# A change to a kernel

A Trainium2 kernel in Tile for eight cores. Each change is traced through the code before it is run; then its result is given, and at the end why.

## The inputs

From the reference program:

~~~python
kernel_name = 'mk_perceiver_d1_seqx_r8_67f90d'
~~~

The reference program's inputs, by name, type and shape, before any split over the cores:

~~~text
x: bfloat16 [128, 32, 128]
ctx_1024: bfloat16 [128, 257, 128]
fside_SxS2_0: bfloat16 [32, 257]
L0_attn_Wq: bfloat16 [128, 128]
L0_attn_bq: bfloat16 [128]
L0_attn_Wk: bfloat16 [128, 128]
L0_attn_bk: bfloat16 [128]
L0_attn_Wv: bfloat16 [128, 128]
L0_attn_bv: bfloat16 [128]
L0_attn_Wo: bfloat16 [128, 128]
L0_attn_bo: bfloat16 [128]
L0_ffn_gate_w: bfloat16 [128, 8]
L0_ffn_w1: bfloat16 [8, 128, 256]
L0_ffn_b1: bfloat16 [8, 256]
L0_ffn_w2: bfloat16 [8, 256, 128]
L0_ffn_b2: bfloat16 [8, 128]
L0_ffn_ln_g: bfloat16 [8, 128]
L0_ffn_ln_b: bfloat16 [8, 128]
~~~

## The kernel

This version passes the check below. Parts that the changes do not touch are left out, as marked.

~~~python
# ... lines 1 to 4 stand in the diff
import concourse.tile as tile
from concourse import mybir
BF = mybir.dt.bfloat16
F32 = mybir.dt.float32
AF = mybir.ActivationFunctionType
ALU = mybir.AluOpType
AX = mybir.AxisListType
NB = 16
L = 32
S = 257
D = 128
H = 16
E = 8
NTB = 4
SCALE = 1.0 / float(np.sqrt(8.0))
def input_shard_spec():
    sh = ("core_a", "core_b", "hbm")
    return {"x": (sh, None, None), "ctx_1024": (sh, None, None)}
def _consts():
    p = np.arange(128)
    cols = {}
    cols["I"] = np.eye(128)
    blk8 = ((p[:, None] % 64) // 8 == np.arange(8)[None, :]).astype(np.float32)
    cols["blk8x"] = np.repeat(blk8[:, :, None], 32, axis=2).reshape(128, 256)
    blk4 = ((p[:, None] % 32) // 8 == np.arange(4)[None, :]).astype(np.float32)
    cols["blk4x"] = np.repeat(blk4[:, :, None], 32, axis=2).reshape(128, 128)
    cols["R4"] = (p[:, None] == 32 * np.arange(4)[None, :]).astype(np.float32)
    cols["ones"] = np.ones((128, 128))
    n_first = sum(v.shape[1] for v in cols.values())
    rep = np.zeros((128, 4, 4, 32))
    for b in range(4):
        for r in range(4):
            rep[32 * b + np.arange(32), b, r, np.arange(32)] = 1
    cols["Irep"] = rep.reshape(128, 512)
    n = np.arange(32)[None, :]
    m = (p % 32)[:, None]
    delta = (n - m).astype(np.float64)
    cols["decay"] = np.where(delta < 0, 0.0, np.maximum(delta, 1.0) ** -0.25)
    cols["maskV"] = (p[:, None] // 32 == (np.arange(32) // 8)[None, :]).astype(np.float32)
    cols["hsel"] = np.tile((p[:, None] // 32 == np.arange(4)[None, :]).astype(np.float32), (1, 16))
    cols["C"] = np.eye(128) - 1.0 / 128
    off, o = {}, 0
    arrs = []
    for k, v in cols.items():
        off[k] = (o, v.shape[1])
# ... lines 50 to 77 stand in the diff
            return K[0:n, o + lo:o + (w if hi is None else hi)]
        xs = cp.tile([128, NTB, D], BF, name="xs")
        V = cp.tile([128, NB, 2, D], BF, name="V")
        Vt = cp.tile([16, D], BF, name="Vt")
        Vz = cp.tile([128, NB, D], BF, name="Vz")
        fst = cp.tile([32, S], BF, name="fst")
        Wq = cp.tile([128, D], BF, name="Wq")
        Wk = cp.tile([128, D], BF, name="Wk")
        Wv = cp.tile([128, D], BF, name="Wv")
        Wo = cp.tile([128, D], BF, name="Wo")
        brow = cp.tile([128, 4, D], BF, name="brow")
        gw = cp.tile([128, E], BF, name="gw")
        w1 = cp.tile([128, E, 2 * D], BF, name="w1")
        b1 = cp.tile([128, E, 2 * D], BF, name="b1")
        w2 = cp.tile([128, E, 2, D], BF, name="w2")
        b2 = cp.tile([1, E, D], BF, name="b2")
        b2z = cp.tile([128, E, D], BF, name="b2z")
        lng = cp.tile([128, E, D], BF, name="lng")
        lnb = cp.tile([128, D], BF, name="lnb")
        wEb = cp.tile([128, NTB, 128], BF, name="wEb")
        ev.memset(Vz[:], 0.0)
        pw = cp.tile([128, E], F32, name="pw")
        eg.memset(pw[:], -0.5)
        xr = xflat.rearrange("(t p) d -> p t d", p=128)
        es_.dma_start(out=xs[:, 0], in_=xr[:, 0])
        ea.dma_start(out=K[:, 0:nfirst], in_=cdram[:, 0:nfirst])
        def load_ctx(eng, b0, b1_):
            eng.dma_start(
                out=V[:, b0:b1_, :, :],
                in_=ctx[b0:b1_, 0:256, :].rearrange("b (p c) d -> p b c d", c=2),
            )
        load_ctx(ea, 0, 2)
        load_ctx(es_, 2, 4)
        es_.dma_start(out=fst[:], in_=fs[:, :])
        es_.dma_start(out=Vt[:], in_=ctx[:, 256, :])
        es_.dma_start(out=xs[:, 1:], in_=xr[:, 1:])
        load_ctx(es_, 4, 8)
        load_ctx(es_, 8, 12)
        for j in range(4):
            es_.dma_start(out=Vz[32 * j:32 * j + 1, j:NB:4, :], in_=ctx[j:NB:4, 256, :].unsqueeze(0))
        load_ctx(es_, 12, 16)
        es_.dma_start(out=K[:, nfirst:], in_=cdram[:, nfirst:])
        es_.dma_start(out=Wq[:], in_=ins["L0_attn_Wq"][:, :])
        es_.dma_start(out=Wk[:], in_=ins["L0_attn_Wk"][:, :])
        es_.dma_start(out=Wv[:], in_=ins["L0_attn_Wv"][:, :])
        es_.dma_start(out=Wo[:], in_=ins["L0_attn_Wo"][:, :])
        es_.dma_start(out=gw[:], in_=ins["L0_ffn_gate_w"][:, :])
        es_.dma_start(out=w2[:], in_=ins["L0_ffn_w2"][:, :, :].rearrange("e (p c) d -> p e c d", c=2))
        es_.dma_start(out=b2[:], in_=ins["L0_ffn_b2"][:, :].unsqueeze(0))
        es_.dma_start(out=w1[:], in_=ins["L0_ffn_w1"][:, :, :].rearrange("e d f -> d e f"))
        es_.dma_start(out=lng[:], in_=ins["L0_ffn_ln_g"][:, :].partition_broadcast(128))
        I = k("I")
        ones = k("ones")
        scr = nc.dram_tensor("scr", [NTB, H, 128, 8], F32)
        If32 = cp.tile([128, 128], F32, name="If32")
        gwf = cp.tile([128, E], F32, name="gwf")
        x1 = cp.tile([128, NTB, D], F32, name="x1")
        x2 = cp.tile([128, NTB, D], F32, name="x2")
        xtT = cp.tile([128, NTB, D], BF, name="xtT")
        wE = cp.tile([128, NTB, E], F32, name="wE")
        wET = cp.tile([128, NTB, D], BF, name="wET")
        mT = cp.tile([128, 2, L], BF, name="mT")
        m256 = cp.tile([128, L], BF, name="m256")
        KT = cp.tile([128, NB, 2, 128], BF, name="KT")
        KTt = cp.tile([128, 16], BF, name="KTt")
        qT = cp.tile([128, NTB, 128], BF, name="qT")
        Qb = cp.tile([128, NB, 8, L], BF, name="Qb")
        w2c = cp.tile([128, E, 2, D], BF, name="w2c")
        VbX = cp.tile([128, NTB, 4, 4, 36], BF, name="VbX")
        osb = cp.tile([128, NTB, D], BF, name="osb")
        every = cp.tile([128, 8, NTB, D], BF, name="every")
        def psb(name, shape, dt_, tag):
            return pp.tile(shape, dt_, name=name, tag=tag, bufs={"s": 3, "nd": 3, "b": 2}[tag])
        def ln_stats(src, tag):
            st = wp.tile([128, 6], F32, name="st" + tag, tag="st" + tag)
            mv = wp.tile([128, 2], F32, name="mv" + tag, tag="mv" + tag)
            rs = wp.tile([128, 1], F32, name="rs" + tag, tag="rs" + tag)
            ev.bn_stats(st[:], src)
            ev.bn_aggr(mv[:], st[:])
            eg.tensor_scalar(rs[:], mv[:, 1:2], 1e-5, None, ALU.add)
            eg.tensor_tensor(rs[:], rs[:], pw[:, 0:1], ALU.pow)
# ... lines 159 to 162 left out
        def late_loads():
            for i, nme in enumerate(("bq", "bk", "bv", "bo")):
                es_.dma_start(out=brow[0:1, i, :], in_=ins["L0_attn_" + nme][:].unsqueeze(0))
            es_.dma_start(out=lnb[0:E, :], in_=ins["L0_ffn_ln_b"][:, :])
        Ets, EMts = {}, {}
        def q_stats(ts):
            n = len(ts)
            mv = wp.tile([128, 4, 2], F32, name="mvq%d" % ts[0], bufs=1)
            rs = wp.tile([128, 4], F32, name="rsq%d" % ts[0], bufs=1)
            for i, t in enumerate(ts):
                st = wp.tile([128, 6], F32, name="stq")
                ev.bn_stats(st[:], xs[:, t, :])
                ev.bn_aggr(mv[:, i, :], st[:])
            eg.tensor_scalar(rs[:, 0:n], mv[:, 0:n, 1], 1e-5, None, ALU.add)
            eg.tensor_tensor(rs[:, 0:n], rs[:, 0:n], pw[:, 0:n], ALU.pow)
            return [(t, mv[:, i, 0:1], rs[:, i:i + 1]) for i, t in enumerate(ts)]
        def q_norm(t, mean, rstd):
            xq = wp.tile([128, D], BF, name="xq", bufs=4)
            ev.tensor_scalar(xq[:], xs[:, t, :], mean, rstd, ALU.subtract, ALU.mult)
            return t, xq
        def q_build(t, xq, eng):
            pq = psb("pq", [128, 128], BF, "b")
            et.transpose(pq[:], xq[:], I)
            ev.tensor_copy(qT[:, t, :], pq[:])
            for jj in range(2):
                eng.tensor_tensor(
                    Qb[:, 4 * t + 2 * jj:4 * t + 2 * jj + 2, :, :],
                    qT[:, t, 64 * jj:64 * jj + 64].rearrange("p (b l) -> p b l", b=2).unsqueeze(2).to_broadcast([128, 2, 8, L]),
                    k("blk8x").rearrange("p (h l) -> p h l", h=8).unsqueeze(1).to_broadcast([128, 2, 8, L]),
                    ALU.mult,
                )
        def pre_k(t, j2):
            pk = psb("pk", [128, 2, 2, 128], BF, "nd")
            for jj in range(2):
                for c in range(2):
                    et.transpose(pk[:, jj, c, :], V[:, 4 * t + 2 * j2 + jj, c, :], I)
            (ea.copy if j2 == 0 else ev.tensor_copy)(KT[:, 4 * t + 2 * j2:4 * t + 2 * j2 + 2, :, :], pk[:])
        def masks():
            pm = psb("pm", [128, 2, L], BF, "b")
            for c in range(2):
                et.transpose(pm[:, c, :], fst[:, c:256:2], k("I", 0, 32, 32))
            ev.tensor_copy(mT[:], pm[:])
            pm2 = psb("pm2", [128, L], F32, "b")
            et.matmul(pm2[:], lhsT=fst[:, 256:257].to_broadcast([32, 128]), rhs=k("I", 0, 32, 32), start=True, stop=True)
            ev.tensor_copy(m256[:], pm2[:])
            pkt = psb("pkt", [128, 16], BF, "b")
            et.transpose(pkt[:], Vt[:], k("I", 0, 16, 16))
            ev.tensor_copy(KTt[:], pkt[:])
        def tail(t):
            Et = wp.tile([128, 2, 256], BF, name="Et")
            for r in range(2):
                rr = slice(64 * r, 64 * r + 64)
                pst = psb("pst", [128, 512], F32, "s")
                for j in range(4):
                    b = 4 * t + j
                    et.matmul(pst[32 * j:32 * j + 32, 0:256], lhsT=KTt[rr, b:b + 1].to_broadcast([64, 32]), rhs=Qb[rr, b, :, :],
                              start=True, stop=True, tile_position=(64 * r, 32 * j))
                ea.activation(Et[:, r, :], pst[:, 0:256], AF.Exp, scale=SCALE)
            EMt = wp.tile([128, 2, 256], BF, name="EMt")
            eg.tensor_tensor(
                EMt[:].rearrange("p r (h l) -> p (r h) l", h=8), Et[:].rearrange("p r (h l) -> p (r h) l", h=8),
                m256[:].unsqueeze(1).to_broadcast([128, H, L]), ALU.mult)
            Ets[t], EMts[t] = Et, EMt
        nmdn, nds, ExMs = {}, {}, {}
        def scores(b):
            Ex = bp.tile([128, 2, 2, 256], BF, name="Ex")
            EM = bp.tile([128, 2, 2, 256], BF, name="EM")
            pss = [psb("ps%d" % r, [128, 2, 256], F32, "s") for r in range(2)]
            for c in range(2):
                for r in range(2):
                    rr = slice(64 * r, 64 * r + 64)
                    et.matmul(pss[r][:, c, :], lhsT=KT[rr, b, c, :], rhs=Qb[rr, b, :, :], start=True, stop=True)
            for r in range(2):
                ea.activation(Ex[:, r], pss[r][:], AF.Exp, scale=SCALE)
                (eg if (b % 4 == 1 and r == 1) else ev).tensor_tensor(
                    EM[:, r].rearrange("p c (h l) -> p c h l", h=8),
                    Ex[:, r].rearrange("p c (h l) -> p c h l", h=8),
                    mT[:].unsqueeze(2).to_broadcast([128, 2, 8, L]), ALU.mult)
            ExMs[b] = (Ex, EM)
        def av(b):
            t, j = b // 4, b % 4
            jj = j % 2
            if jj == 0:
                nds[b // 2] = psb("nd", [128, 2, 2, 128], F32, "nd")
            nd = nds[b // 2]
# ... lines 248 to 253 stand in the diff
                        lh = slice(128 * (g % 2), 128 * (g % 2) + 128)
                        if s < 2:
                            rhs = (EM, Ex)[q][:, g // 2, s, lh]
                            lhsT = V[:, b, s, r] if q == 0 else ones[:, 0:32]
                        else:
                            rhs = (EMt, Et)[q][:, g // 2, lh]
                            lhsT = Vz[:, b, r] if q == 0 else k("R4", j, j + 1).to_broadcast([128, 32])
                        et.matmul(nd[r, jj, q, :], lhsT=lhsT, rhs=rhs, start=(s == 0), stop=(s == 2), tile_position=(0, 32 * g))
        def evac(t, j2):
            if j2 == 0:
                nm = wp.tile([128, 4, 4, L], BF, name="nm")
                dn = wp.tile([128, 4, 4, L], BF, name="dn")
                nmdn[t] = (nm, dn)
            nm, dn = nmdn[t]
            nd = nds.pop(2 * t + j2)
            blk = k("blk4x").rearrange("p (h l) -> p h l", h=4)
            ea.copy(
                dn[:, :, 2 * j2:2 * j2 + 2, :].rearrange("p h b l -> p b h l"),
                nd[:, :, 1, :].rearrange("p j (h l) -> p j h l", h=4))
            ev.tensor_tensor(
# ... lines 274 to 280 stand in the diff
                    for q in q_stats([1, 2, 3]):
                        qst[q[0]] = q
                elif b == 2:
                    for q in range(1, 4):
                        qst[q] = q_norm(*qst[q])
                elif b in (3, 5, 7):
                    q_build(*qst[(b - 1) // 2], eg)
                    if b == 3:
# ... lines 289 to 299 stand in the diff
                if t + 1 < NTB:
                    if j == 0:
# ... lines 302 to 312 stand in the diff
                et.matmul(po[:, 128 + h4:144:4], lhsT=dn[:, h4, :, :].rearrange("p b l -> p (b l)"), rhs=k("R4"), start=True, stop=True)
            for h4 in range(4):
                et.matmul(po[:, 0:128], lhsT=nm[:, h4, :, :].rearrange("p b l -> p (b l)"), rhs=I, start=(h4 == 0), stop=(h4 == 3))
            rd = wp.tile([128, H], F32, name="rd")
            ev.reciprocal(rd[:], po[:, 128:144])
            o1 = wp.tile([128, H, 8], F32, name="o1")
# ... lines 319 to 343 stand in the diff
                et.matmul(pqk[:, i, :], lhsT=brow[:, i, :], rhs=ones, start=False, stop=True)
            qk = wp.tile([128, 2, 128], BF, name="qk")
            ev.tensor_copy(qk[:], pqk[:])
            Kb = wp.tile([128, 4, 8, L], BF, name="Kb")
            for jh in range(2):
                (ev if jh == 0 or t == NTB - 1 else eg).tensor_tensor(
                    Kb[:, 2 * jh:2 * jh + 2],
                    qk[:, 1, 64 * jh:64 * jh + 64].rearrange("p (b l) -> p b l", b=2).unsqueeze(2).to_broadcast([128, 2, 8, L]),
                    k("blk8x").rearrange("p (h l) -> p h l", h=8).unsqueeze(1).to_broadcast([128, 2, 8, L]),
                    ALU.mult)
            pv = psb("pv", [128, 4, 128], F32, "b")
            for j in range(4):
                et.matmul(pv[:, j, :], lhsT=xnT[:, j, :, :].rearrange("p r l -> p (r l)"), rhs=Wv[:], start=True, stop=False)
                et.matmul(pv[:, j, :], lhsT=ones, rhs=brow[:, 2, :], start=False, stop=True)
# ... lines 358 to 364 stand in the diff
            for g2 in range(2):
                for j in range(4):
                    for r in range(2):
# ... lines 368 to 381 stand in the diff
                    et.matmul(pnd[32 * j:32 * j + 32, g, :], lhsT=ED[:, g, j, :], rhs=VbX[:, t, j, g, :], start=True, stop=True, tile_position=(0, 32 * j))
            rdb = wp.tile([128, 4, 4], F32, name="rdb")
            ev.reciprocal(rdb[:], pnd[:, :, 32:36])
            o2 = wp.tile([128, 4, 4, 8], BF, name="o2")
# ... lines 386 to 412 stand in the diff
            ev.tensor_copy(sc[:], pg[:])
            mx = wp.tile([128, 8], F32, name="mx")
            ev.max(mx[:], sc[:])
            dl = wp.tile([128, 1], F32, name="dl")
            ev.tensor_tensor(dl[:], mx[:, 0:1], mx[:, 1:2], ALU.subtract)
            th = wp.tile([128, 1], F32, name="th")
            ea.activation(th[:], dl[:], AF.Tanh, scale=0.5)
            a_ = wp.tile([128, 1], F32, name="a_")
            ev.tensor_scalar(a_[:], th[:], -0.5, 0.5, ALU.mult, ALU.add)
            m1 = wp.tile([128, E], F32, name="m1")
            ev.tensor_scalar(m1[:], sc[:], mx[:, 0:1], th[:], ALU.is_ge, ALU.mult)
            m2 = wp.tile([128, E], F32, name="m2")
# ... lines 425 to 436 stand in the diff
                for ee in range(2):
                    e = 2 * e2 + ee
                    for c in range(2):
# ... lines 440 to 446 stand in the diff
                pz = psb("pz", [128, 4, D], F32, "nd")
                et.matmul(pz[:], lhsT=xtT[:, t, :], rhs=k("C").unsqueeze(1).to_broadcast([128, 4, 128]), start=True, stop=False)
                et.matmul(pz[:], lhsT=ones, rhs=b2z[:, es, :], start=False, stop=False)
                for e4 in range(4):
                    e = 4 * hf + e4
                    for c in range(2):
                        et.matmul(pz[:, e4, :], lhsT=hT[:, e, c, :], rhs=w2c[:, e, c, :], start=False, stop=(e4 == 3 and c == 1))
                sq = wp.tile([128, 4, D], BF, name="sq")
# ... lines 455 to 498 stand in the diff
                inc = cc.remote_dma_broadcast_einops(every[:, :, t0:t1], osb[:, t0:t1, :], remote_sem=recv, repeat="R p t d -> S p R t d")
# ... lines 500 to 544 stand in the diff
~~~

## The check

Each version is built for the chip and then run in the instruction-level simulator with its race detector on. The run must end, and the outputs must be finite and agree with the reference within bounds. A version can fail by a data race, a semaphore race, a deadlock, NaN or inf, wrong values, a read of memory that it has not written, or a refusal by the build. The simulator fills memory that was never written with NaN and refuses most reads of bytes that still belong to an earlier tile. Tile gives a tile its slot at its first write; tiles of one tag take their slots in the order in which the code first writes them, while other ready work may be reordered; a deadlock over slots is found when the kernel is built.

## Change 1, to the kernel above

~~~diff
--- before.py
+++ after.py
@@ -1,4 +1,3 @@
-import heapq
 import numpy as np
 import ml_dtypes
 import concourse.bass as bass
@@ -50,28 +49,268 @@
         o += v.shape[1]
         arrs.append(v.astype(np.float32))
     return np.concatenate(arrs, axis=1).astype(ml_dtypes.bfloat16), off, n_first
-class Pin:
-    def __init__(self, tc, eng, name, on):
-        self.tc, self.eng, self.name, self.on = tc, eng, name, on
+SLOT_LAT = {"vector": 0.14, "scalar": 0.2, "gpsimd": 0.08, "tensor": 0.2}
+TB_BIAS = 6.0
+class Recorder:
+    def __init__(self, tc):
+        self.tc, self.ops, self.tiles, self.tb, self.cut = tc, [], {}, 0, True
+    def split(self):
+        self.cut = True
+    def add(self, eng, calls, dur, lat, reads, writes, kind=None):
+        self.ops.append(dict(eng=eng, calls=calls, dur=dur, lat=lat, reads=reads, writes=writes, tb=self.tb, kind=kind, pin=True))
+    def barrier_op(self, eng, fn, reads):
+        self.split()
+        self.add(eng, [fn], 0.3, 3.0, [region(r) for r in reads], [], "send")
+    def record(self, name, eng, attr, args, kw):
+        aps = [(i, v) for i, v in list(enumerate(args)) + list(kw.items()) if hasattr(v, "ap") and hasattr(v, "tensor")]
+        outs = [v for i, v in aps if i in ("out", 0) or i == "accum_out"]
+        ins = [v for i, v in aps if not (i in ("out", 0) or i == "accum_out")]
+        f = getattr(eng, attr)
+        call = lambda: f(*args, **kw)
+        reads, writes = [region(v) for v in ins], [region(v) for v in outs]
+        if name == "tensor" and attr == "matmul" and not kw.get("start", True):
+            reads = reads + writes
+        dur, lat = cost(name, attr, args, kw, outs, ins)
+        kind = None
+        if name == "scalar" and attr == "activation":
+            fn = str(args[2])
+            kind = "exp" if "Exp" in fn else "gelu" if "Gelu" in fn else None
+        if name == "tensor" and not self.cut and self.ops and self.ops[-1]["eng"] == "tensor":
+            o = self.ops[-1]
+            o["calls"].append(call)
+            o["dur"] += dur
+            o["reads"] += reads
+            o["writes"] += writes
+        else:
+            self.add(name, [call], dur + (0.1 if name == "tensor" else 0.0), lat, reads, writes, kind)
+        self.cut = False
+    def schedule(self):
+        ops = self.ops
+        n = len(ops)
+        preds = [set() for _ in range(n)]
+        hist = {}
+        touch = {}
+        last_exp, last_dma = [], {}
+        for i, o in enumerate(ops):
+            for regs, wr in ((o["reads"], False), (o["writes"], True)):
+                for r in regs:
+                    for (j, r2, w2) in hist.get(r[0], ()):
+                        if j != i and (wr or w2) and overlap(r, r2):
+                            preds[i].add(j)
+            for regs, wr in ((o["reads"], False), (o["writes"], True)):
+                for r in regs:
+                    hist.setdefault(r[0], []).append((i, r, wr))
+                    touch.setdefault(r[0], set()).add(i)
+            if o["kind"] == "exp":
+                last_exp.append(i)
+        exp_src = {r[0] for i in last_exp for r in ops[i]["reads"]}
+        feeds = [i for i, o in enumerate(ops) if o["eng"] == "tensor" and any(r[0] in exp_src for r in o["writes"])]
+        gelu_src = {r[0] for o in ops if o["kind"] == "gelu" for r in o["reads"]}
+        for i, o in enumerate(ops):
+            if o["kind"] == "gelu":
+                preds[i].update(last_exp)
+            if o["eng"] == "tensor" and any(r[0] in gelu_src for r in o["writes"]):
+                preds[i].update(feeds)
+            if o["kind"] == "load":
+                if o["eng"] in last_dma:
+                    preds[i].add(last_dma[o["eng"]])
+                last_dma[o["eng"]] = i
+        succ = [[] for _ in range(n)]
+        for i in range(n):
+            for j in preds[i]:
+                succ[j].append(i)
+        def edge(j, i):
+            if ops[j]["kind"] == "load" and ops[i]["kind"] == "load" and ops[j]["eng"] == ops[i]["eng"]:
+                return 0.0
+            if ops[j]["kind"] == "exp" and ops[i]["kind"] == "gelu":
+                return 0.0
+            if ops[j]["eng"] == ops[i]["eng"] and ops[j]["eng"] in ("tensor",):
+                return 0.0
+            return ops[j]["lat"]
+        bl = [0.0] * n
+        for i in range(n - 1, -1, -1):
+            bl[i] = ops[i]["dur"] + max([edge(i, k) + bl[k] for k in succ[i]] or [0.0])
+        prio = [bl[i] + TB_BIAS * (NTB - 1 - ops[i]["tb"]) for i in range(n)]
+        npred = [len(p) for p in preds]
+        ready = [0.0] * n
+        cand = {}
+        for i in range(n):
+            if npred[i] == 0:
+                cand.setdefault(ops[i]["eng"], set()).add(i)
+        first, remaining, cap, held = {}, {}, {}, {}
+        for name, idx in touch.items():
+            if name in self.tiles:
+                tag, bufs = self.tiles[name]
+                cap[tag] = bufs
+                held.setdefault(tag, [0.0] * bufs)
+                remaining[name] = len(idx)
+        alloc, endt = set(), {}
+        free, order, dma_free = {}, [], 0.0
+        table = None
+        done = 0
+        while done < n:
+            best = None
+            for e, cs in cand.items():
+                fe = free.get(e, 0.0)
+                eb = None
+                for i in cs:
+                    t = max(fe, ready[i])
+                    ok = True
+                    need = {}
+                    for r in ops[i]["writes"]:
+                        if r[0] in self.tiles and r[0] not in alloc:
+                            need.setdefault(self.tiles[r[0]][0], set()).add(r[0])
+                    for tag, names in need.items():
+                        h = sorted(held[tag])
+                        if len(h) < len(names):
+                            ok = False
+                            break
+                        t = max(t, h[len(names) - 1])
+                    if not ok:
+                        continue
+                    key = (t if t > fe + 1e-9 else fe, -prio[i], i)
+                    if eb is None or key < eb[0]:
+                        eb = (key, t, i, need)
+                if eb and (best is None or eb[0] < best[0]):
+                    best = eb + (e,)
+            assert best is not None, "no instruction can be issued"
+            _, t, i, need, e = best
+            o = ops[i]
+            cand[e].discard(i)
+            for tag, names in need.items():
+                for nm in names:
+                    held[tag].remove(min(held[tag]))
+                    alloc.add(nm)
+            dur = o["dur"]
+            if o["kind"] in ("exp", "gelu") and table != o["kind"]:
+                dur += 1.3 if table else 0.0
+                table = o["kind"]
+            end = t + dur
+            free[e] = end
+            fin = end + o["lat"]
+            if o["kind"] in ("load", "dma"):
+                dma_free = max(dma_free, end + 0.2) + o["xfer"]
+                fin = dma_free + o["lat"]
+            o["t"] = t
+            order.append(i)
+            for nm in {r[0] for r in o["reads"] + o["writes"]}:
+                if nm in remaining:
+                    remaining[nm] -= 1
+                    endt[nm] = max(endt.get(nm, 0.0), fin)
+                    if remaining[nm] == 0:
+                        held[self.tiles[nm][0]].append(endt[nm])
+            for k in succ[i]:
+                lt = edge(i, k)
+                ready[k] = max(ready[k], (fin if lt == o["lat"] else end + lt))
+                npred[k] -= 1
+                if npred[k] == 0:
+                    cand.setdefault(ops[k]["eng"], set()).add(k)
+            done += 1
+        self.span = max(free.values())
+        for i in order:
+            for c in ops[i]["calls"]:
+                r = c()
+                if ops[i]["kind"] != "send":
+                    self.tc.keep_in_program_order(r)
+def region(ap):
+    name = ap.tensor.name
+    pairs = ap.ap
+    if "DRAM" in str(ap.space).upper():
+        span = sum(abs(st) * (c - 1) for st, c in pairs)
+        return (name, 0, 1, ap.offset, ap.offset + span + 1)
+    F = 1
+    for d in ap.tensor.shape[1:]:
+        F *= d
+    span = sum(abs(st) * (c - 1) for st, c in pairs[1:])
+    step = max(1, pairs[0][0] // F)
+    p0, f0 = ap.offset // F, ap.offset % F
+    return (name, p0, p0 + step * (pairs[0][1] - 1) + 1, f0, f0 + span + 1)
+def overlap(a, b):
+    return a[1] < b[2] and b[1] < a[2] and a[3] < b[4] and b[3] < a[4]
+def free_elems(ap):
+    n = 1
+    for _, c in ap.ap[1:]:
+        n *= c
+    return n
+def is_psum(ap):
+    return "PSUM" in str(ap.space).upper()
+def cost(name, attr, args, kw, outs, ins):
+    if attr == "dma_start":
+        return 0.45, 0.9
+    n = max(free_elems(v) for v in outs + ins) if outs + ins else 1
+    wide = any(str(v.dtype).endswith("32") for v in outs + ins)
+    ps = any(is_psum(v) for v in outs + ins)
+    lat = SLOT_LAT[name]
+    if name == "vector":
+        if attr == "reciprocal":
+            return (8 * n + 60) / 960, lat
+        if attr in ("tensor_reduce", "bn_stats"):
+            return (n + 60) / 960, lat
+        if attr == "memset":
+            return n / 1900 + 0.01, lat
+        return ((n + 120) if ps else (n + 60) if wide else (n / 2 + 58)) / 960, lat
+    if name == "scalar":
+        return (n + 61) / 1200, lat
+    if name == "gpsimd":
+        if "pow" in str(args):
+            return 0.35 + 0.158 * n, lat
+        if attr == "memset":
+            return n / 1150, lat
+        if attr == "tensor_copy":
+            return n / 1000 + 0.1, lat
+        return 2.1e-3 * n + 0.1 if attr == "tensor_tensor" else 0.18, lat
+    nn = free_elems(outs[0])
+    lhsT = kw.get("lhsT", ins[0] if ins else None)
+    kk, mm = lhsT.ap[0][1], free_elems(lhsT)
+    par = (4 if kk <= 32 else 2 if kk <= 64 else 1) * (4 if mm <= 32 else 2 if mm <= 64 else 1)
+    if par >= 8 and "tile_position" not in kw:
+        par = 1
+    if "tile_position" not in kw and mm <= 64:
+        par = 1
+    f = 4 if str(lhsT.dtype).endswith("float32") else 1
+    return max(0.012, nn * 0.65e-3 * f / par), lat
+class Rec:
+    def __init__(self, R, eng, name):
+        self.R, self.eng, self.name = R, eng, name
     def __getattr__(self, attr):
-        f = getattr(self.eng, attr)
-        def g(*a, **k):
-            r = f(*a, **k)
-            return self.tc.keep_in_program_order(r) if self.name in self.on else r
-        return g
+        if attr == "dma_start":
+            def dma(out, in_):
+                R = self.R
+                kind = "load" if "DRAM" in str(in_.space).upper() and "scr" not in in_.tensor.name else "dma"
+                R.split()
+                R.add(self.name, [lambda: self.eng.dma_start(out=out, in_=in_)], 0.45, 0.9, [region(in_)], [region(out)], kind)
+                nb = 1
+                for _, c in out.ap:
+                    nb *= c
+                R.ops[-1]["xfer"] = nb * 2 / 180e3 if kind == "load" else 0.9
+                R.split()
+            return dma
+        return lambda *a, **k: self.R.record(self.name, self.eng, attr, a, k)
+class RecPool:
+    def __init__(self, R, pool, name, bufs):
+        self.R, self.pool, self.name, self.bufs = R, pool, name, bufs
+    def tile(self, shape, dt_, name, tag=None, bufs=None):
+        kw = {}
+        if tag is not None:
+            kw["tag"] = tag
+        if bufs is not None:
+            kw["bufs"] = bufs
+        t = self.pool.tile(shape, dt_, name=name, **kw)
+        self.R.tiles[t[:].tensor.name] = ((self.name, tag or name), bufs or self.bufs)
+        return t
 def kernel(tc, ins, outs):
     nc = tc.nc
-    everything = ("vector", "scalar", "gpsimd", "tensor", "sync")
-    on = set(everything)
-    ev, ea, eg, et, es_ = (Pin(tc, getattr(nc, n), n, on) for n in ("vector", "scalar", "gpsimd", "tensor", "sync"))
+    R = Recorder(tc)
+    ev, ea, eg, et, es_ = (Rec(R, getattr(nc, n), n) for n in ("vector", "scalar", "gpsimd", "tensor", "sync"))
     x, ctx, fs = ins["x"], ins["ctx_1024"], ins["fside_SxS2_0"]
     out = outs[0]
     carr, coff, nfirst = _consts()
     cdram = nc.inline_tensor(carr, name="consts")
     xflat = x[:, :, :].flatten_outer_dims()
     oflat = out[:, :, :].flatten_outer_dims()
-    with tc.sbuf_pool(name="const", bufs=1) as cp, tc.sbuf_pool(name="work", bufs=3) as wp, \
-            tc.sbuf_pool(name="big", bufs=4) as bp, tc.psum_pool(name="ps", bufs=1) as pp:
+    with tc.sbuf_pool(name="const", bufs=1) as cp, tc.sbuf_pool(name="work", bufs=3) as wp_, \
+            tc.sbuf_pool(name="big", bufs=4) as bp_, tc.psum_pool(name="ps", bufs=1) as pp_:
+        wp, bp, pp = (RecPool(R, p, n, b) for p, n, b in ((wp_, "work", 3), (bp_, "big", 4), (pp_, "ps", 1)))
         K = cp.tile([128, carr.shape[1]], BF, name="K")
         def k(name, lo=0, hi=None, n=128):
             o, w = coff[name]
@@ -248,6 +487,7 @@
             Ex, EM = ExMs.pop(b)
             Et, EMt = Ets[t], EMts[t]
             for q in (1, 0):
+                R.split()
                 for s in range(3):
                     for g in range(4):
                         r = slice(32 * g, 32 * g + 32)
@@ -274,7 +514,7 @@
                 nm[:, :, 2 * j2:2 * j2 + 2, :].rearrange("p h b l -> p b h l"),
                 nd[:, :, 0, :].rearrange("p j (h l) -> p j h l", h=4),
                 blk.unsqueeze(1).to_broadcast([128, 2, 4, L]), ALU.mult)
-        def gen_A():
+        def do_A():
             for b in range(NB + 1):
                 t, j = b // 4, b % 4
                 if b == 1:
@@ -289,11 +529,14 @@
                         ev.memset(b1[:], 0.0)
                         ev.memset(b2z[:], 0.0)
                         es_.dma_start(out=b1[0:1, :, :], in_=ins["L0_ffn_b1"][:, :].unsqueeze(0))
+                R.tb = min(t, NTB - 1)
                 if b < NB:
                     scores(b)
                     if j == 0:
                         tail(t)
+                R.split()
                 if b > 0:
+                    R.tb = (b - 1) // 4
                     av(b - 1)
                     if j % 2 == 0:
                         evac((b - 1) // 4, ((b - 1) % 4) // 2)
@@ -302,11 +545,7 @@
                         pass
                     elif j >= 2:
                         pre_k(t + 1, j - 2)
-                if j == 1 and t > 0:
-                    spawn(0.0, gen_post(t - 1))
-                yield 1.35
-            spawn(0.0, gen_post(NTB - 1))
-        def gen_post(t):
+        def do_post(t):
             nm, dn = nmdn[t]
             po = psb("po", [128, 144], F32, "nd")
             for h4 in range(4):
@@ -319,25 +558,20 @@
             ev.tensor_tensor(
                 o1[:], po[:, 0:128].rearrange("p (h e) -> p h e", h=H),
                 rd[:].unsqueeze(2).to_broadcast([128, H, 8]), ALU.mult)
-            yield 1.0
             osc = wp.tile([128, D], F32, name="osc")
             es_.dma_start(out=scr[t].rearrange("h p e -> p h e"), in_=o1[:])
             for y0 in range(2):
                 es_.dma_start(
                     out=osc[y0:128:2, :],
                     in_=scr[t].rearrange("h (j y l) e -> y j h (l e)", j=4, y=2)[y0])
-            yield 5.6
             eg.tensor_tensor(x1[:, t, :], osc[:], xs[:, t, :], ALU.add)
-            spawn(0.4, gen_B(t))
-        def gen_B(t):
+        def do_B(t):
             xn = wp.tile([128, D], BF, name="xn")
             layernorm(x1[:, t, :], xn[:], "b")
-            yield 2.2
             pT = psb("pT", [128, 512], F32, "b")
             et.matmul(pT[:], lhsT=xn[:], rhs=k("Irep"), start=True, stop=True)
             xnT = wp.tile([128, 4, 4, L], BF, name="xnT")
             ea.copy(xnT[:].rearrange("p b r l -> p (b r l)"), pT[:])
-            yield 1.1
             pqk = psb("pqk", [128, 2, 128], F32, "b")
             for i, w in ((1, Wk), (0, Wq)):
                 et.matmul(pqk[:, i, :], lhsT=w[:], rhs=xnT[:, :, 0, :], start=True, stop=False)
@@ -358,7 +592,6 @@
             ev.tensor_tensor(
                 VbX[:, t].rearrange("p j g c -> p (j g) c")[:, :, 0:32], pv[:].rearrange("p j (g c) -> p (j g) c", g=4),
                 k("maskV").unsqueeze(1).to_broadcast([128, 16, 32]), ALU.mult)
-            yield 2.3
             ED = wp.tile([128, 4, 4, L], BF, name="ED")
             Eb = wp.tile([128, 2, 256], BF, name="Eb")
             psq = [psb("pS%d" % r, [128, 512], F32, "s") for r in range(2)]
@@ -368,14 +601,11 @@
                         rr = slice(64 * r, 64 * r + 64)
                         o_ = 128 * g2 + 32 * j
                         et.matmul(psq[r][:, o_:o_ + 32], lhsT=Kb[rr, j, 4 * g2:4 * g2 + 4, :].rearrange("p h l -> p (h l)"), rhs=qk[rr, 0, 32 * j:32 * j + 32], start=True, stop=True)
-            if t == NTB - 1:
-                exps_done()
             for r in range(2):
                 ea.activation(Eb[:, r, :], psq[r][:, 0:256], AF.Exp, scale=SCALE)
             ev.tensor_tensor(
                 ED[:].rearrange("p g b l -> p (g b) l"), Eb[:].rearrange("p r (x l) -> p (r x) l", l=L),
                 k("decay").unsqueeze(1).to_broadcast([128, 16, L]), ALU.mult)
-            yield 1.7
             pnd = psb("pnd", [128, 4, 36], F32, "b")
             for g in range(4):
                 for j in range(4):
@@ -386,27 +616,21 @@
             ev.tensor_tensor(
                 o2[:], pnd[:, :, 0:32].rearrange("p g (k e) -> p g k e", k=4),
                 rdb[:].unsqueeze(3).to_broadcast([128, 4, 4, 8]), ALU.mult)
-            yield 1.2
             po2 = psb("po2", [128, 128], BF, "b")
             et.transpose(po2[:], o2[:].rearrange("p g k e -> p (g k e)"), I)
             o2T = wp.tile([128, 128], BF, name="o2T")
             ea.copy(o2T[:], po2[:])
-            yield 0.6
             px = psb("px", [128, 128], F32, "b")
             et.matmul(px[:], lhsT=ones, rhs=brow[:, 3, :], start=True, stop=False)
             et.matmul(px[:], lhsT=o2T[:], rhs=Wo[:], start=False, stop=True)
             ev.tensor_tensor(x2[:, t, :], px[:], x1[:, t, :], ALU.add)
-            yield 1.6
             xt = wp.tile([128, D], F32, name="xt")
             layernorm(x2[:, t, :], xt[:], "c")
-            yield 2.0
             pT3 = psb("pT3", [128, 128], F32, "b")
             et.transpose(pT3[:], xt[:], If32[:])
             xtf = wp.tile([128, 128], F32, name="xtf")
             ev.tensor_copy(xtf[:], pT3[:])
             ea.copy(xtT[:, t, :], pT3[:])
-            spawn(0.0, gen_C(t), c_gate)
-            yield 0.8
             pg = psb("pg", [128, E], F32, "b")
             et.matmul(pg[:], lhsT=xtf[:], rhs=gwf[:], start=True, stop=True)
             sc = wp.tile([128, E], F32, name="sc")
@@ -425,12 +649,10 @@
             ev.tensor_scalar(m2[:], sc[:], mx[:, 1:2], a_[:], ALU.is_ge, ALU.mult)
             ev.tensor_tensor(wE[:, t, :], m1[:], m2[:], ALU.add)
             ev.tensor_copy(wEb[:, t, 0:E], wE[:, t, :])
-            yield 1.8
             pw8 = psb("pw8", [128, 128], BF, "b")
             et.transpose(pw8[:], wEb[:, t, :], I)
             ev.tensor_copy(wET[:, t, :], pw8[:])
-            yield 0
-        def gen_C(t):
+        def do_C(t):
             hT = wp.tile([128, E, 2, 128], BF, name="hT", bufs=4)
             for e2 in range(4):
                 ph = psb("ph", [128, 2, 2, 128], F32, "s")
@@ -440,7 +662,6 @@
                         et.matmul(ph[:, ee, c, :], lhsT=w1[:, e, c:256:2], rhs=xtT[:, t, :], start=True, stop=False)
                         et.matmul(ph[:, ee, c, :], lhsT=b1[:, e, c:256:2], rhs=ones, start=False, stop=True)
                 ea.activation(hT[:, 2 * e2:2 * e2 + 2], ph[:], AF.Gelu)
-                yield 0.6
             zg = wp.tile([128, E, D], BF, name="zg")
             for hf in range(2):
                 es = slice(4 * hf, 4 * hf + 4)
@@ -455,44 +676,35 @@
                 ea.activation(sq[:], pz[:], AF.Square)
                 ss = wp.tile([128, 4], F32, name="ss")
                 ev.tensor_reduce(ss[:], sq[:], AX.X, ALU.add)
-                yield 1.6
                 rz = wp.tile([128, 4], F32, name="rz")
                 eg.tensor_scalar(rz[:], ss[:], 1.0 / D, 1e-6, ALU.mult, ALU.add)
                 eg.tensor_tensor(rz[:], rz[:], pw[:, 0:4], ALU.pow)
                 eg.tensor_tensor(rz[:], rz[:], wE[:, t, es], ALU.mult)
-                yield 1.7
                 zc = wp.tile([128, 4, D], BF, name="zc")
                 ev.tensor_tensor(zc[:], pz[:], rz[:].unsqueeze(2).to_broadcast([128, 4, D]), ALU.mult)
                 ev.tensor_tensor(zg[:, es, :], zc[:], lng[:, es, :], ALU.mult)
-                yield 0.3
-            yield 1.2
             pf = psb("pf", [128, D], F32, "b")
             et.matmul(pf[:], lhsT=wET[:, t, :], rhs=lnb[:], start=True, stop=False)
             for e in range(E):
                 et.matmul(pf[:], lhsT=I, rhs=zg[:, e, :], start=False, stop=(e == E - 1))
             ev.tensor_tensor(osb[:, t, :], pf[:], x2[:, t, :], ALU.add)
-            c_done(t)
-            yield 0
         def weights_prep():
             eg.tensor_copy(gwf[:], gw[:])
             eg.tensor_copy(If32[:], I)
             eg.tensor_copy(VbX[:].rearrange("p t j g c -> p (t j g) c")[:, :, 32:36],
                            k("hsel", 0, 4).unsqueeze(1).to_broadcast([128, NTB * 16, 4]))
-            yield 6.0
             w2s = wp.tile([128, 16], F32, name="w2s", bufs=1)
             for e in range(E):
                 ev.tensor_reduce(w2s[:, 2 * e:2 * e + 2], w2[:, e], AX.X, ALU.add)
                 eg.tensor_scalar(w2s[:, 2 * e:2 * e + 2], w2s[:, 2 * e:2 * e + 2], 1.0 / D, None, ALU.mult)
                 eg.tensor_tensor(
                     w2c[:, e], w2[:, e], w2s[:, 2 * e:2 * e + 2].unsqueeze(2).to_broadcast([128, 2, D]), ALU.subtract)
-                yield 1.5
             b2s = wp.tile([1, E], F32, name="b2s", bufs=1)
             for h in range(2):
                 hs = slice(4 * h, 4 * h + 4)
                 ev.tensor_reduce(b2s[:, hs], b2[:, hs], AX.X, ALU.add)
                 eg.tensor_scalar(b2s[:, hs], b2s[:, hs], 1.0 / D, None, ALU.mult)
                 eg.tensor_tensor(b2z[0:1, hs], b2[:, hs], b2s[:, hs].unsqueeze(2).to_broadcast([1, 4, D]), ALU.subtract)
-                yield 1.5
         def send(t0, t1):
             with tc.collective(replica_groups=[list(range(8))], shared_outs=[every[:, :, t0:t1]], sems=1) as cc:
                 (recv,) = cc.sems
@@ -500,45 +712,28 @@
                 cc.wait_inc(recv, inc, acquire=[every[:, :, t0:t1]])
             ofr = oflat.rearrange("(r t p) d -> t p r d", r=8, t=NTB)
             for t in range(t0, t1):
-                (es_ if t % 2 else ea).dma_start(out=ofr[t], in_=every[:, :, t])
-        queue, seq, now, gates = [], [0], [0.0], {"exps": None}
-        c_gate = "exps"
-        def spawn(dt, g, gate=None):
-            t0 = now[0] + dt
-            if gate is not None:
-                if gates[gate] is None:
-                    held.append(g)
-                    return
-                t0 = max(t0, gates[gate])
-                gates[gate] = t0 + 3.2
-            seq[0] += 1
-            heapq.heappush(queue, (t0, seq[0], g))
-        held = []
-        def exps_done():
-            gates["exps"] = now[0] + 0.8
-            for g in held:
-                spawn(0.0, g, "exps")
-        done = set()
-        def c_done(t):
-            done.add(t)
-            if done == {0, 1, 2}:
-                send(0, 3)
-            elif len(done) == NTB:
-                send(3, 4)
-        qst = {}
-        for q in q_stats([0]):
-            q_build(*q_norm(*q), ev)
+                (nc.sync if t % 2 else nc.scalar).dma_start(out=ofr[t], in_=every[:, :, t])
+        R.tb = 0
+        do_q0 = q_stats([0])
+        q_build(*q_norm(*do_q0[0]), ev)
         pre_k(0, 0)
         pre_k(0, 1)
         masks()
         for mt in (brow, lnb, wEb):
             eg.memset(mt[:], 0.0)
         late_loads()
-        now[0] = 5.0
-        spawn(0.0, gen_A())
-        spawn(12.0, weights_prep())
-        while queue:
-            now[0], _, g = heapq.heappop(queue)
-            dt = next(g, None)
-            if dt is not None:
-                spawn(dt, g)
+        qst = {}
+        do_A()
+        for t in range(NTB):
+            R.tb = t
+            do_post(t)
+            do_B(t)
+        weights_prep()
+        for t in range(NTB):
+            R.tb = t
+            do_C(t)
+            if t == 2:
+                R.barrier_op("gpsimd", lambda: send(0, 3), [osb[:, 0:3]])
+            elif t == 3:
+                R.barrier_op("gpsimd", lambda: send(3, 4), [osb[:, 3:4]])
+        R.schedule()
~~~

### Trace

1. Hunks in order.
 - `heapq` goes.
 - `Pin` becomes `Recorder`, `region`, `overlap`, `cost`, `Rec` and `RecPool`. Engine calls are stored and later issued by `R.schedule()`.
 - `ev`, `ea`, `eg`, `et`, `es_` become `Rec`. Pools `work`, `big` and `ps` become `RecPool`. `const` (`cp`) stays bare.
 - `av` gains `R.split()` before each `q` (PSUM tag `nd`).
 - `gen_A`, `gen_post`, `gen_B`, `gen_C` become plain `do_*` functions. Yields, spawns and `exps_done`/`c_done` go. `do_A` sets `R.tb`.
 - `weights_prep` loses its yields. It writes `gwf`, `If32`, `VbX[..., 32:36]`, `w2c`, `b2z`.
 - `send` issues its output DMAs through `nc.sync`/`nc.scalar`.
 - The driver is now straight-line: q0, `pre_k`, `masks`, `late_loads`, `do_A`, four times (`do_post`, `do_B`), `weights_prep`, four times `do_C` with sends, then `R.schedule()`.

2. Does recording lose or misbind an operand? `outs` takes index 0 or `out`. In `et.matmul(nd[...], lhsT=..., rhs=...)` the output is positional 0 and both operands are reads. `call = lambda: f(*args, **kw)` sits inside a method, so each call has its own binding. The `dma` lambda binds `out, in_` the same way. A `start=False` matmul adds `reads = reads + writes`. Nothing is lost here.

3. What direction do dependencies take? In `schedule`, op i scans `hist`, which holds only earlier recorded ops, and adds `preds[i].add(j)` when `(wr or w2) and overlap(r, r2)`. So a read recorded before a write makes the write wait for the read. The order of recording decides what each read sees, and the list scheduler cannot turn a read around to follow a later-recorded write. The question for every tile is therefore whether its writer is recorded first.

4. Accumulation groups after regrouping. The Trainium skill's PSUM page says `first_mm` clears the written bits of the whole bank on the quadrants written, so two open groups in one bank and quadrant that both use `first_mm` break each other. `nd` is 2*2*128 fp32 = 2048 bytes, one bank, holding both `jj` and both `q`. For one `q`, `s` = 0, 1, 2 over `g` = 0..3 is recorded as consecutive tensor calls. After `R.split()` they join one op through `o["calls"].append(call)`, and an op's calls are issued together. The q=1 and q=0 groups are separate ops, so one ends before the other starts, and `av(b+1)` forms further ops. `pz` likewise is one run of tensor calls from `start=True` to `e4 == 3 and c == 1`. The groups stay whole.

5. Slots. `nm` and `dn` have 3 buffers for t = 0..3. `evac(3, 0)` is recorded before `do_post(0)`, which reads `nm(0)`. The scheduler requires a free entry in `held[tag]` before a first write, and an entry returns only when `remaining[nm] == 0`, so a `po`, likely `po(0)`, is issued first. With `nd` at 3 buffers, `nd(6)` and `nd(7)` can be held while `po(0)` takes the third. If greedy choices did block, `assert best is not None` would fire. Whether `pst(3)` could starve `scores` of `s` slots turns on modelled times and is not settled here.

6. Loads and memsets. `eg.memset(mt[:], 0.0)` for `brow`, `lnb`, `wEb` is recorded before `late_loads()`. `ev.memset(b1[:], 0.0)` and the `b2z` memset are recorded in `do_A`, before the DMA to `b1[0:1]` and before the `b2z[0:1, hs]` write in `weights_prep`. `w2c` and `b2z` are read in `do_C`, which is recorded after `weights_prep`. Those writers are in time.

7. The other products of `weights_prep`: who reads them, and when?
 - `eg.tensor_copy(If32[:], I)` is the writer of `If32`. Its reader is `et.transpose(pT3[:], xt[:], If32[:])` in `do_B`.
 - `eg.tensor_copy(gwf[:], gw[:])` is the writer of `gwf`. Its reader is `et.matmul(pg[:], lhsT=xtf[:], rhs=gwf[:], ...)` in `do_B`.
 - `VbX[...][:, :, 32:36]` is written from `hsel`. Its reader is the `pnd` matmul with `rhs=VbX[:, t, j, g, :]`, all 36 columns, in `do_B`. The write inside `do_B` covers only `[:, :, 0:32]`.

8. Run the driver by hand. t=0: `do_post(0)`, `do_B(0)` record the reads of `VbX[:, 0]`, `If32` and `gwf`. t=1 and t=2 do the same, and t=3 closes the loop. Only then does `weights_prep()` record the three copies. In the old driver `spawn(12.0, weights_prep())` ran its first segment at time 12, while `gen_B(0)` could start only after `gen_A` had reached `j == 1 and t > 0` (b = 5, about 5.0 + 5*1.35 = 11.75) plus 1.0 + 5.6 + 0.4, so about 18.75. That order is now reversed.

9. Does scheduling rescue it? By step 3 the op `eg.tensor_copy(If32[:], I)` finds four earlier reads of `If32` in `hist` and takes all four as predecessors. `VbX` is one region spanning all t; the copy overlaps the reads of every t and also waits for them. `gwf` is the same. With `c()` followed by `keep_in_program_order(r)`, the reads are emitted first. Tile derives its dependencies from that order too, so it sees writes after reads.

10. What do the reads meet? `If32` and `gwf` come from `cp` with one buffer each and get a slot at first write, which now lies after their first read. At the transpose of t=0 `If32` has never been written by any printed line. The `VbX` columns 32 to 35 are unwritten at the first `pnd` matmul as well; simulated, they would be NaN, and `ev.reciprocal(rdb[:], pnd[:, :, 32:36])` would carry it on.

11. Remaining places. `barrier_op` reads `osb[:, 0:3]`, whose writers precede it as recorded. The output DMAs leave the pinned order but still read `every` after the acquire. Gelu ops take every `exp` as predecessor, and all exps are recorded before `do_C`, so no cycle arises.

12. Weighing. The reads of `If32`, `gwf` and `VbX[..., 32:36]` before their only writers are certain on every schedule, since the recorder enforces them. The slot blockage of step 5 is only possible. `If32` and `gwf` have no written bytes, nor even a slot, at the read, so the expected failure is a refused read of unwritten memory. NaN in a result is the second candidate, if the reads are let through.

Verdict before the run: it reads memory that it has not written, or goes out of bounds (chance of passing: 3 in 100).

### Result

The version read memory that it had not written, or went out of bounds.

~~~text
concourse.bass_interp.WorkerFailure: Worker process crashed during simulation: 1 (exit code 1), 2 (exit code 1), 3 (exit code 1), 4 (exit code 1), 5 (exit code 1), 6 (exit code 1), 7 (exit code 1), 8 (exit code 1)
Worker 1 raised RuntimeError: Attempt to read data for sbuf tensor VbX_141 (id: 41) accessed memory that's partially uninitialized
(The other workers' errors are in this exception's `raised`, and on stderr.)
~~~

## Trying a fix

Steps 7 to 10 already found this. `VbX_141` is the `VbX` tile: "partially uninitialized" fits columns 32:36 unwritten in the `pnd` matmul, which precedes the `If32` and `gwf` reads. The three copies of `weights_prep()` must be recorded before their readers in `do_B(0)`, and its `b2z` write after the `b2z` memset in `do_A()`, which it overwrites.

~~~diff
--- before.py
+++ after.py
@@ -725,9 +725,9 @@
         qst = {}
         do_A()
+        weights_prep()
         for t in range(NTB):
             R.tb = t
             do_post(t)
             do_B(t)
-        weights_prep()
         for t in range(NTB):
             R.tb = t
~~~

Every reader of `VbX`, `If32` and `gwf` now finds its writer in `hist` and waits for it. `R.tb` is 3 at both places, so the bias of these operations stays the same, and no tile is added. The list schedule changes, so a blocked slot in tag `s` or `nd` remains possible. A fault later than the first `pnd` matmul could also have been hidden, since no worker ran past it. Both look less likely than a pass. Chance of passing: 82 in 100.

The patched version passed the check.

The pass confirms that the inversion was the fault and that this order builds without a blocked slot; the patched version was not run on a chip. The move cures the fault, keeps the recorder whole and mends `If32` and `gwf` too, though no run tested those two alone. The forecast's "no worker ran past it" is not shown: only Worker 1's error is printed.

## Why change 1 failed

The rule comes from `schedule`: operand overlaps give predecessors only from `hist`, so a read waits only for writes recorded earlier. Before the change, `spawn(12.0, weights_prep())` made the copies at 17.0 (`t0 = now[0] + dt`, `now[0] = 5.0`), ahead of the first `gen_B` at about 18.75.

By the code a chip would be harmed (not run): denominators, the transpose's identity and gate weights would come from whatever bytes lay there.

The trace in hindsight. The trace's forecast was right, and steps 7 to 9 decided it by the real cause.

Step 10 is false in "simulated, they would be NaN, and `ev.reciprocal(rdb[:], pnd[:, :, 32:36])` would carry it on": the read of `VbX` was refused. Step 12 rests the refusal on "`If32` and `gwf` have no written bytes"; the tile met first is `VbX`, partly written, because the `pnd` matmul precedes the `pT3` transpose in `do_B`.

Step 5 left a slot blockage open; both the failing and the patched version were built and reached simulation, so neither had one. Step 8 is false in "ran its first segment at time 12": `spawn` adds 12.0 to `now[0] = 5.0`, so that segment ran at 17.0, still before `gen_B(0)`. The times 11.75 and 18.75 recount correctly.

To carry over. When timed generators are replaced by a recorder that takes dependencies from recording order, check for each read that a writer of every byte it takes, including a writer that fills only some columns, is recorded before it.
